# A change to a kernel

A Trainium2 kernel in raw Bass. Each change is traced through the code before it is run; then its result is given, and at the end why.

## The inputs

From the reference program:

~~~python
kernel_name = 'mk_hybrid_d1_jaxref_r8_27fb6d'
~~~

The reference program's inputs, by name, type and shape:

~~~text
L0_attn_a_hidden_states: float32 [2, 512, 512]
L0_attn_a_in_proj_w: float32 [18560, 512]
L0_attn_a_conv_w: float32 [10240, 1, 4]
L0_attn_a_conv_b: float32 [10240]
L0_attn_a_dt_bias: float32 [128]
L0_attn_a_A_log: float32 [128]
L0_attn_a_D: float32 [128]
L0_attn_a_norm_w: float32 [8192]
L0_attn_a_out_proj_w: float32 [512, 8192]
L0_attn_b_weight: float32 [512, 512]
L0_attn_b_mask: int32 [512, 512]
L0_ffn_gate_w: float32 [16, 512]
L0_ffn_w_gate_up: float32 [16, 256, 512]
L0_ffn_w_down: float32 [16, 512, 128]
L0_ffn_shared_w_gate_up: float32 [1024, 512]
L0_ffn_shared_w_down: float32 [512, 512]
~~~

## The kernel

This version passes the check below. Parts that the changes do not touch are left out, as marked.

~~~python
import concourse.bass as bass
from concourse import mybir
from contextlib import ExitStack
TOK, HID = 1024, 512
BATCH = 2
SEQ = TOK // BATCH
HEADS, HD, STATE, GROUPS = 128, 64, 128, 8
DIN = HEADS * HD
GW = DIN // GROUPS
GH = HEADS // GROUPS
TAPS = 4
EPS = 1e-5
P = 128
TT = TOK // P
CH = SEQ // P
KT = HID // P
XT = GW // P
CONV = 2 + XT
EXPERTS, SHARED = 16, 4
BLOCKS = EXPERTS + SHARED
def hybrid_layer(nc, x_d, wconv_d, wgate_d, wout_d, wdt_d, cpar_d, gpar_d, dtb_d, alog_d,
                 wsp_d, mask_d, wr_d, wffn_d, out_d, heads_scratch, rows_scratch):
    f32, f32r, bf16 = mybir.dt.float32, mybir.dt.float32r, mybir.dt.bfloat16
    i32, u32 = mybir.dt.int32, mybir.dt.uint32
    ALU = mybir.AluOpType
    ACT = mybir.ActivationFunctionType
    AX = mybir.AxisListType.X
    ctx = ExitStack()
    with ctx:
        def sb(name, shape, dt=f32):
            return ctx.enter_context(nc.sbuf_tensor(name, shape, dt))
        def sem(name):
            return ctx.enter_context(nc.semaphore(name))
        X = sb("X", [P, TT, HID])
        xh = sb("xh", [P, KT, TOK], f32r)
        xl = sb("xl", [P, KT, TOK], f32r)
        NRAW = 4
# ... lines 38 to 42 left out
        cv = sb("cv", [P, 4, SEQ])
        BT = sb("BT", [P, TOK])
        CT = sb("CT", [P, TOK])
        Bt = sb("Bt", [P, TT, P])
        G = sb("G", [P, TT, P])
        Y = sb("Y", [P, TT, GW])
        xs = sb("xs", [P, 3, CH, P])
        xd = sb("xd", [P, 2, CH - 1, P])
        L = sb("L", [P, 4, SEQ])
        S = sb("S", [P, 2, CH - 1, P])
        yo = sb("yo", [P, CH - 1, P])
        gt = sb("gt", [P, 2, HID])
        junk = sb("junk", [P, 2, HID], bf16)
        hp = sb("hp", [P, TT, 5, GH])
        rows = sb("rows", [P, TOK], bf16)
# ... lines 58 to 60 left out
        pick_last = sb("pick_last", [P, P])
# ... lines 62 to 66 left out
        eps_c = sb("eps_c", [P, 2])
        mv = sb("mv", [P, TT, 2])
        bst = sb("bst", [P, TT, 6])
        sd8 = sb("sd8", [P, TT])
        rs8 = sb("rs8", [P, TT])
# ... lines 72 to 90 left out
        bank = [ctx.enter_context(nc.psum_tensor(f"bank{n}", [P, HID], f32)) for n in range(8)]
        TR, LB, DG, SO = 3, (4, 5), 6, 7
        def b4(n):
            return bank[n][:, :].rearrange("p (a b) -> p a b", a=4)
        Yf = Y[:, :, :].rearrange("p a b -> p (a b)")
        HPW = TT * 5 * GH
        hp_all = Yf[:, 0:GROUPS * HPW].rearrange("p (g t k h) -> p g t k h", g=GROUPS, t=TT, k=5)
        c_hm = Yf[:, GROUPS * HPW:GROUPS * HPW + TOK]
        dt_hm = Yf[:, GROUPS * HPW + TOK:GROUPS * HPW + 2 * TOK]
        v_hm = L[:, 0:2, :].rearrange("p a b -> p (a b)")
        u_hm = L[:, 2:4, :].rearrange("p a b -> p (a b)")
        s_hm = xs[:, 0:2, :, :].rearrange("p a b c -> p (a b c)")
        z_hm = G[:, :, :].rearrange("p a b -> p (a b)")
        p_hm = Bt[:, :, :].rearrange("p a b -> p (a b)")
        scanm = BT[:, 0:SEQ]
        cpart = cv[:, 0:3, :].rearrange("p a b -> p (a b)").bitcast(bf16).rearrange("p (a b) -> p a b", a=3)
        tok_c = CT[:, :].rearrange("p (a b) -> p a b", a=TT)
        wsp = Yf[:, 0:KT * HID].rearrange("p (k n) -> p k n", k=KT)
        mski = Yf[:, KT * HID:2 * KT * HID].rearrange("p (k n) -> p k n", k=KT).bitcast(i32)
        mskf = Yf[:, 2 * KT * HID:3 * KT * HID].rearrange("p (k n) -> p k n", k=KT)
        x_in = [sem(f"x_in{n}") for n in range(4)]
        par_in = sem("par_in")
        dtw_in = sem("dtw_in")
        const_ok = sem("const_ok")
        phase = sem("phase")
        scr_out = sem("scr_out")
        ln_st, ln_mv, ln_sd, ln_rs, ln_xn, ln_tr, ln_hi, ln_lo = (sem("ln_" + n) for n in
            ("st", "mv", "sd", "rs", "xn", "tr", "hi", "lo"))
        dve_self = sem("dve_self")
        act_step, pe_step = sem("act_step"), sem("pe_step")
        pool_self = sem("pool_self")
        NCONV, NGATE = CONV * BATCH, 2 * TT
        NBIG = NCONV + NGATE + TT
        UNITS = XT * BATCH
        PIECES = CONV + 2 * KT + XT
        per = {}
        def counted(name, n):
            s = sem(name)
            per[name] = (s, n)
            return name
# ... lines 131 to 138 left out
        EARLY = 9
# ... lines 140 to 146 left out
        row_mm = counted("row_mm", 2 * UNITS)
        fall_ok = counted("fall_ok", 2 * UNITS)
        decay_ok = counted("decay_ok", 2 * UNITS)
        lg_ok = counted("lg_ok", 2 * UNITS)
        xs_ok = counted("xs_ok", UNITS)
        xd_ok = counted("xd_ok", UNITS)
# ... lines 153 to 156 left out
        off_ok = counted("off_ok", UNITS)
# ... lines 158 to 171 left out
        cpar_in, gpar_in, hp_in, rows_in = sem("cpar_in"), sem("gpar_in"), sem("hp_in"), sem("rows_in")
# ... lines 173 to 190 left out
        FIT = BLOCKS // 2
        def inc(instr, name, n=1):
            instr.then_inc(per[name][0], n)
        def now(eng, name, i, n):
            eng.wait_ge(per[name][0], per[name][1] * (i + 1) + n)
        def before(eng, name, i, n):
            eng.wait_ge(per[name][0], per[name][1] * i + n)
        def credit(eng, names):
            for name in names:
                eng.sem_inc(per[name][0], per[name][1])
        def phase_end(eng, n):
            eng.drain().then_inc(phase, 1)
            eng.wait_ge(phase, 4 * n)
        W_SLOT = [0, 1, 2, 3, 4, 5, 6, 7, 8, 9, 2, 3, 4, 5, 0, 1, 8, 9, 2, 3, 4, 5, 6, 7, 8, 9]
        W_LAST = ([2 * p + 2 for p in range(CONV)] + [NCONV + TT] * KT + [NCONV + 2 * TT] * KT + [NBIG] * XT)
        W_TICK = [0, 0] + [2 * p - 3 for p in range(2, CONV)] + [16, 16, 17, 18, 20, 21, 22, 23] \
            + [28, 29, 30, 31, 32, 33, 36, 36]
        def earlier(slots, p):
            for q in range(p - 1, -1, -1):
                if slots[q] == slots[p]:
                    return q, False
            for q in range(len(slots) - 1, p - 1, -1):
                if slots[q] == slots[p]:
                    return q, True
        def w_slot_free(eng, i, p):
            q, prev = earlier(W_SLOT, p)
            (before if prev else now)(eng, big_mm, i, W_LAST[q])
        R_SLOT = [p % NRAW for p in range(PIECES)]
        R_COUNT = [R_SLOT.count(n) for n in range(NRAW)]
        def raw_arrived(eng, i, p):
            n = R_SLOT[p]
            eng.wait_ge(raw_in[n], (i * R_COUNT[n] + R_SLOT[:p + 1].count(n)) * 16)
        def piece_split(eng, i, p, wait=now):
            if p < PIECES - XT:
                wait(eng, w_lo, i, p + 1)
            else:
                wait(eng, wo_lo, i, p - (PIECES - XT) + 1)
        def big_bank(k):
            return k % 3
        def big_bank_free(eng, i, k):
            q, wait = (k - 3, now) if k >= 3 else (max(q for q in range(NBIG) if q % 3 == k), before)
            if q < NCONV:
                wait(eng, taps, i, 3 * q + 3)
            elif q < NCONV + NGATE:
                wait(eng, gate_ok, i, q - NCONV + 1)
            else:
                wait(eng, res_ok, i, q - NCONV - NGATE + 1)
        TR_ORDER = ["B0", "B1", "G0", "G1"] + [f"x{u}" for u in range(UNITS)] \
            + [f"y{t}.{m}" for t in range(TT) for m in range(2)]
        def tr_done(eng, i, what):
            now(eng, tr_mm, i, TR_ORDER.index(what) + 1)
        def tr_bank_free(eng, i, what):
            n = TR_ORDER.index(what)
            last, wait = (TR_ORDER[n - 1], now) if n else (TR_ORDER[-1], before)
            if last[0] == "B":
                wait(eng, tr_act, i, int(last[1]) + 1)
            elif last[0] == "G":
                wait(eng, g_act, i, int(last[1]) + 1)
            elif last[0] == "x":
                wait(eng, tr_act, i, 2 + int(last[1:]) + 1)
            else:
                t, m = map(int, last[1:].split("."))
                wait(eng, y_lo, i, 2 * t + m + 1)
        def conv_done(eng, i, n):
            if n <= EARLY:
                now(eng, conv_early, i, n)
            else:
                now(eng, conv_late, i, n - EARLY)
        T_B, T_G, T_X, A_, B_, C_, D_ = 4, 6, 8, 9, 10, 11, 11
        def unit(u):
            return u // 2, u % 2
        NORM_AT = NCONV + NGATE + 2
        def y_evac(k):
            first = NCONV + NGATE
            if k == first - 3:
                return [(0, 0)]
            if k == first - 1:
                return [(0, 1)]
            t = k - first
            return [(t, 0), (t, 1)] if 1 <= t < TT else []
        def conv_unit(k):
            return k // 2, k % 2
        def gate_unit(k):
            return (k - NCONV) // TT, (k - NCONV) % TT
        PH_LN0, PH_PREP, PH_MIXER, PH_LN1, PH_FFN1, PH_LN2, PH_SP, PH_LN3, PH_FFN2 = range(1, 10)
        PREP = dict(scan=21, tokc=29, diff=30, tables=32, cend=30, act=38)
        FFN_ORDER = [("gu", 0, 0), ("gu", 0, 1), ("dn", 0, 0), ("gu", 1, 0), ("dn", 0, 1), ("gu", 1, 1),
                     ("dn", 1, 0), ("dn", 1, 1)]
        DN_LAST = (TT, 2 * TT)
        A_LAST = (4, 8, 12, 16)
        def dn_index(a, t):
            return a * TT + t
        block = ctx.enter_context(nc.Block())
        @block.sync
        def _(sp):
            xv = x_d.rearrange("(t p) h -> p t h", p=P)
            for n in range(4):
                sp.dma_start(X[:, 2 * n:2 * n + 2, :], xv[:, 2 * n:2 * n + 2, :]).then_inc(x_in[n], 16)
            sp.dma_start(raw[:, 3, :], wdt_d).then_inc(dtw_in, 16)
            sp.dma_start(dtb[:, :], dtb_d).then_inc(par_in, 16)
            sp.dma_start(alog[:, :], alog_d).then_inc(par_in, 16)
            sp.dma_start(rraw[:, :, :], wr_d).then_inc(rt_in, 16)
            sp.wait_ge(dve_self, 1)
            with sp.Fori(0, GROUPS) as i:
                before(sp, taps, i, 3 * NCONV)
                sp.dma_start(cpar[:, :, :], cpar_d[i]).then_inc(cpar_in, 16)
                before(sp, wo_lo, i, XT)
                before(sp, ydiag_ok, i, UNITS)
                sp.dma_start(gpar[:, :], gpar_d[i]).then_inc(gpar_in, 16)
                for p in range(PIECES):
                    q, prev = earlier(R_SLOT, p)
                    piece_split(sp, i, q, before if prev else now)
                    if p < CONV:
                        src = wconv_d[i, p]
                    elif p < CONV + 2 * KT:
                        src = wgate_d[i, p - CONV]
                    else:
                        src = wout_d[i, p - CONV - 2 * KT]
                    sp.dma_start(raw[:, R_SLOT[p], :], src).then_inc(raw_in[R_SLOT[p]], 16)
            now(sp, w_lo, GROUPS - 1, PIECES - XT)
            now(sp, wo_lo, GROUPS - 1, XT)
            for run in range(2):
                if run == 0:
                    sp.wait_ge(phase, 4 * PH_MIXER)
                    sp.dma_start(wsp, wsp_d.rearrange("k p n -> p k n")).then_inc(sp_in, 16)
                    sp.dma_start(mski, mask_d.rearrange("k p n -> p k n")).then_inc(spm_in, 16)
                with sp.Fori(run * FIT, run * FIT + FIT) as i:
                    for p in range(6):
                        if p < NRAW:
                            before(sp, f_lo, i, {0: 5, 1: 6, 2: 3, 3: 4}[p])
                        else:
                            now(sp, f_lo, i, p - NRAW + 1)
                        sp.dma_start(raw[:, p % NRAW, :], wffn_d[(i - run * FIT) * 6 + p]).then_inc(
                            fraw_in[p % NRAW], 16)
            sp.wait_ge(phase, 4 * PH_FFN2)
            sp.dma_start(out_d.rearrange("(t p) h -> p t h", p=P), X[:, :, :]).then_inc(out_done, 16)
            sp.wait_ge(out_done, 16)
        def fraw_arrived(eng, i, p):
            eng.wait_ge(fraw_in[p % NRAW], 16 * (i * (2 if p % NRAW < 2 else 1) + (2 if p >= NRAW else 1)))
        @block.gpsimd
        def _(pool):
            credit(pool, (w_lo, g_ok, conv_vt, conv_late, xd_ok, y_ok, y_gated, f_lo, a_lo))
            steps = [0]
            def step(instr):
                steps[0] += 1
                instr.then_inc(pool_self, 1)
                pool.wait_ge(pool_self, steps[0])
            step(pool.memset(ident[:, :], 0.0))
            step(pool.affine_select(out=ident[:, :], in_=ident[:, :], compare_op=ALU.not_equal, fill=1.0,
                                    base=0, pattern=[[-1, P]], channel_multiplier=1))
            step(pool.memset(pick_last[:, :], 0.0))
            step(pool.affine_select(out=pick_last[:, :], in_=pick_last[:, :], compare_op=ALU.not_equal,
                                    fill=1.0, base=-(P - 1), pattern=[[0, P]], channel_multiplier=1))
            step(pool.memset(causal[:, :], 1.0))
            step(pool.affine_select(out=causal[:, :], in_=causal[:, :], compare_op=ALU.is_ge, fill=0.0,
                                    base=0, pattern=[[1, P]], channel_multiplier=-1))
            step(pool.memset(rows[:, :], 0.0))
            step(pool.memset(pick_head[:, :, :], 0.0))
            for n in range(3):
                step(pool.affine_select(out=pick_head[:, :, :], in_=pick_head[:, :, :],
                                        compare_op=ALU.not_equal, fill=1.0, base=-n * GH,
                                        pattern=[[-1, GH], [0, P]], channel_multiplier=1))
            step(pool.memset(blocks32[:, :], 0.0))
            for q in range(4):
                step(pool.memset(blocks32[32 * q:32 * q + 32, 32 * q:32 * q + 32], 1.0))
            step(pool.iota(iota_i[:, :], pattern=[[1, EXPERTS]], base=0, channel_multiplier=0))
            step(pool.tensor_copy(iota_f[:, :], iota_i[:, :]))
            step(pool.memset(eps_c[:, 0:1], EPS))
            step(pool.memset(eps_c[:, 1:2], 4 * EPS))
            step(pool.memset(scanm, 1.0))
            step(pool.memset(scanm.rearrange("p (a b) -> p a b", a=CH)[:, :, 0:1], 0.0))
            step(pool.memset(comb[:, EXPERTS:BLOCKS, :], 0.5))
            pool.sem_inc(const_ok, 1)
            phase_end(pool, PH_LN0)
            phase_end(pool, PH_PREP)
            with pool.Fori(0, GROUPS) as i:
                for k in range(NBIG + 4):
                    u = k - (B_ - 1)
                    if 0 <= u < UNITS:
                        pair, b = unit(u)
                        if u == 0:
                            pool.wait_ge(hp_in, 16 * (i + 1))
                        now(pool, tr_act, i, 2 + u + 1)
                        if u >= 2:
# ... lines 375 to 425 left out
                    def w_part(p):
                        now(pool, f_hi, i, p + 1)
                        inc(pool.tensor_tensor(wl[:, p, :], raw[:, p % NRAW, :], wh[:, p, :],
                                               ALU.subtract), f_lo)
                    def a_part(j):
                        now(pool, a_hi, i, j + 1)
                        inc(pool.tensor_tensor(al[:, j % 2, :, :].rearrange("p a b -> p (a b)"),
                                               gt[:, j % 2, :],
                                               ah[:, j % 2, :, :].rearrange("p a b -> p (a b)"),
                                               ALU.subtract), a_lo)
# ... lines 436 to 444 left out
        def _(act):
            credit(act, (w_hi, tap0, conv_th, tr_act, g_act, fall_ok, decay_ok, gate_th, sq_ok, nrm_sd, y_hi, f_hi, f_th, a_hi))
            steps = [0]
            def step(instr):
                steps[0] += 1
                instr.then_inc(act_step, 1)
                return steps[0]
            def layer_norm(n):
                act.wait_ge(ln_mv, TT * (n + 1))
                nc.scalar.activation(sd8[:, :], mv[:, :, 1], ACT.Sqrt, bias=eps_c[:, 0:1]).then_inc(ln_sd, 1)
                for t in range(TT):
                    act.wait_ge(ln_tr, n * TT + t + 1)
                    nc.scalar.activation(xh[:, :, t * P:(t + 1) * P], b4(t), ACT.Copy).then_inc(ln_hi, 1)
            act.wait_ge(const_ok, 1)
            layer_norm(0)
            act.wait_ge(dtw_in, 16)
            nc.scalar.activation(wh[:, 0, :], raw[:, 3, :], ACT.Copy).then_inc(act_step, 1)
            steps[0] += 1
            act.wait_ge(par_in, 32)
            step(nc.scalar.activation(acol[:, 0:1], alog[:, :], ACT.Exp))
            phase_end(act, PH_LN0)
            for b in range(BATCH):
                act.wait_ge(pe_step, b + 1)
                n = step(nc.scalar.activation(v_hm[:, b * SEQ:(b + 1) * SEQ], bank[b][:, :], ACT.Identity,
                                              bias=dtb[:, 0:1]))
            act.wait_ge(act_step, n)
            n = step(nc.scalar.activation(u_hm, v_hm, ACT.Abs))
            act.wait_ge(act_step, n)
            n = step(nc.scalar.activation(u_hm, u_hm, ACT.Exp, scale=-1.0))
            act.wait_ge(dve_self, PREP["tokc"])
            act.wait_ge(pe_step, 4)
            for g in range(GROUPS):
                hs = slice(g * GH, (g + 1) * GH)
                step(nc.scalar.activation(hp_all[:, g, :, 2, :], tok_c[:, :, hs], ACT.Exp))
                for m in range(2):
                    n = step(nc.scalar.activation(hp_all[:, g, 4 * m:4 * m + 4, 4, :], b4(6 + m)[:, :, hs],
                                                  ACT.Exp))
            assert n == PREP["cend"], n
            act.wait_ge(dve_self, PREP["diff"])
            for g in range(GROUPS):
                n = step(nc.scalar.activation(hp_all[:, g, :, 3, :], hp_all[:, g, :, 3, :], ACT.Exp))
            assert n == PREP["act"], n
            act.wait_ge(dve_self, PREP["tables"])
            act.dma_start(heads_scratch.rearrange("g p n -> p g n"),
                          Yf[:, 0:GROUPS * HPW].rearrange("p (g n) -> p g n", g=GROUPS)).then_inc(scr_out, 16)
            for n in range(3):
                for g in range(GROUPS):
                    act.dma_start(rows_scratch[g, n * GH:(n + 1) * GH, :],
                                  cpart[g * GH:(g + 1) * GH, n, :]).then_inc(scr_out, 16)
            act.wait_ge(scr_out, 16 * (1 + 3 * GROUPS))
            phase_end(act, PH_PREP)
            with act.Fori(0, GROUPS) as i:
                before(act, off_ok, i, UNITS)
                before(act, xd_ok, i, UNITS)
                before(act, decay_ok, i, 2 * UNITS)
                act.dma_start(hp[:, :, :, :].rearrange("p a b c -> p (a b c)"),
                              heads_scratch[i]).then_inc(hp_in, 16)
                before(act, row_mm, i, 2 * UNITS)
                act.dma_start(rows[0:3 * GH, :], rows_scratch[i]).then_inc(rows_in, 16)
                for k in range(NBIG + 4):
                    if k - T_G in (1, 2):
                        b = k - T_G - 1
                        tr_done(act, i, f"G{b}")
                        if b == 0:
                            before(act, lg_ok, i, 2 * UNITS)
                        inc(nc.scalar.activation(G[:, b * CH:(b + 1) * CH, :], b4(TR), ACT.Copy,
                                                 scale=0.25), g_act)
                    if k - T_B in (1, 2):
# ... lines 513 to 519 left out
                    if 0 <= u < UNITS:
                        pair, b = unit(u)
                        tr_done(act, i, f"x{u}")
                        if u == 0:
                            before(act, tr_mm, i, len(TR_ORDER))
                            before(act, sq_ok, i, NGATE)
                        inc(nc.scalar.activation(Y[:, b * CH:(b + 1) * CH, pair * P:(pair + 1) * P], b4(TR),
                                                 ACT.Copy, scale=0.5), tr_act)
                    for p in range(PIECES):
                        if W_TICK[p] == k:
# ... lines 530 to 537 left out
                    if k < NCONV:
                        tile, b = conv_unit(k)
                        if k == 0:
                            act.wait_ge(cpar_in, 16 * (i + 1))
                        now(act, big_mm, i, k + 1)
                        if tile >= 2 and k - 4 < 4:
                            before(act, tr_mm, i, TR_ORDER.index(f"x{UNITS - 4 + k - 4}") + 1)
                        elif tile >= 2:
                            tr_done(act, i, f"x{k - 8}")
# ... lines 547 to 565 left out
                    if 0 <= u < UNITS:
                        pair, b = unit(u)
                        for h in range(2):
                            n = 2 * u + h
                            if n == 0:
                                act.wait_ge(hp_in, 16 * (i + 1))
                            now(act, row_mm, i, n + 1)
                            if u >= 2:
# ... lines 574 to 623 left out
            for run in range(2):
                if run == 0:
                    act.wait_ge(sp_ok, 1)
                    for kt in range(KT):
                        nc.scalar.activation(wh[:, 6 + kt, :], wsp[:, kt, :], ACT.Copy).then_inc(sp_ok, 1)
                else:
                    layer_norm(2)
# ... lines 631 to 634 left out
                act.wait_ge(rt_dve, run * 3 + 2)
                nc.scalar.activation(pr[:, :, :], pr[:, :, :], ACT.Exp).then_inc(rt_dve, 1)
                with act.Fori(run * FIT, run * FIT + FIT) as i:
                    def w_part(p):
                        fraw_arrived(act, i, p)
                        e, kind = divmod(p, 3)
                        if kind < 2:
                            before(act, u_mm, i, 2 * e + 2)
                        else:
                            before(act, dn_mm, i, DN_LAST[e])
                        inc(nc.scalar.activation(wh[:, p, :], raw[:, p % NRAW, :], ACT.Copy), f_hi)
# ... lines 646 to 668 left out
        def _(dve):
# ... lines 670 to 672 left out
            def step(instr):
                steps[0] += 1
                instr.then_inc(dve_self, 1)
                dve.wait_ge(dve_self, steps[0])
                return steps[0]
            TS, STT, TTn = nc.vector.tensor_scalar, nc.vector.scalar_tensor_tensor, nc.vector.tensor_tensor
            def layer_norm(n):
                for t in range(TT):
                    if n == 0 and t % 2 == 0:
                        dve.wait_ge(x_in[t // 2], 16)
                    nc.vector.bn_stats(bst[:, t, :], X[:, t, :]).then_inc(ln_st, 1)
                for t in range(TT):
                    dve.wait_ge(ln_st, n * TT + t + 1)
                    nc.vector.bn_aggr(mv[:, t, :], bst[:, t, :]).then_inc(ln_mv, 1)
                dve.wait_ge(ln_sd, n + 1)
                nc.vector.reciprocal(rs8[:, :], sd8[:, :]).then_inc(ln_rs, 1)
                dve.wait_ge(ln_rs, n + 1)
                def lo(t):
                    dve.wait_ge(ln_hi, n * TT + t + 1)
                    TTn(xl[:, :, t * P:(t + 1) * P], b4(t), xh[:, :, t * P:(t + 1) * P],
                        ALU.subtract).then_inc(ln_lo, 1)
                for t in range(TT):
                    if t >= 2:
                        dve.wait_ge(ln_tr, n * TT + t - 1)
                    TS(gt[:, t % 2, :], X[:, t, :], mv[:, t, 0:1], rs8[:, t:t + 1], ALU.subtract,
                       ALU.mult).then_inc(ln_xn, 1)
                    if t >= 1:
                        lo(t - 1)
                lo(TT - 1)
            layer_norm(0)
            dve.wait_ge(act_step, 1)
            step(TTn(wl[:, 0, :], raw[:, 3, :], wh[:, 0, :], ALU.subtract))
            dve.wait_ge(act_step, 2)
            step(TS(acol[:, 1:2], acol[:, 0:1], -1.0, None, ALU.mult))
            phase_end(dve, PH_LN0)
            dve.wait_ge(act_step, 6)
            step(TS(s_hm, u_hm, 2.0, None, ALU.add))
            step(nc.vector.reciprocal(s_hm, s_hm))
            step(TTn(s_hm, s_hm, u_hm, ALU.mult))
            step(TTn(z_hm, s_hm, s_hm, ALU.mult))
            step(TS(p_hm, z_hm, 1.0 / 19, None, ALU.mult))
            for n in range(8, 0, -1):
                step(STT(p_hm, p_hm, 1.0 / (2 * n + 1), z_hm, ALU.add, ALU.mult))
            step(STT(p_hm, p_hm, 1.0, s_hm, ALU.add, ALU.mult))
            step(TS(p_hm, p_hm, 2.0, None, ALU.mult))
            step(STT(dt_hm, v_hm, 0.0, p_hm, ALU.max, ALU.add))
            step(TS(p_hm, dt_hm, acol[:, 1:2], None, ALU.mult))
            for b in range(BATCH):
                step(nc.vector.tensor_tensor_scan(c_hm[:, b * SEQ:(b + 1) * SEQ], scanm,
                                                  p_hm[:, b * SEQ:(b + 1) * SEQ], 0.0, ALU.mult, ALU.add))
            assert steps[0] == PREP["scan"], steps
            step(nc.vector.tensor_copy(cpart[:, 0, :], c_hm))
            step(TTn(s_hm, c_hm, cpart[:, 0, :], ALU.subtract))
            step(nc.vector.tensor_copy(cpart[:, 1, :], s_hm))
            step(TTn(z_hm, s_hm, cpart[:, 1, :], ALU.subtract))
            step(nc.vector.tensor_copy(cpart[:, 2, :], z_hm))
            dve.wait_ge(pe_step, 3)
            for m in range(2):
                step(nc.vector.tensor_copy(tok_c[:, 4 * m:4 * m + 4, :], b4(2 + m)))
            for m in range(2):
                for g in range(GROUPS):
                    hs = slice(g * GH, (g + 1) * GH)
                    nc.vector.tensor_copy(hp_all[:, g, 4 * m:4 * m + 4, 0, :], b4(2 + m)[:, :, hs])
                    last = nc.vector.tensor_copy(hp_all[:, g, 4 * m:4 * m + 4, 1, :], b4(4 + m)[:, :, hs])
            step(last)
            assert steps[0] == PREP["tokc"], steps
            dve.wait_ge(act_step, PREP["cend"])
            for g in range(GROUPS):
                for m in range(2):
                    last = TTn(hp_all[:, g, 4 * m:4 * m + 4, 3, :], b4(6 + m)[:, :, g * GH:(g + 1) * GH],
                               tok_c[:, 4 * m:4 * m + 4, g * GH:(g + 1) * GH], ALU.subtract)
            step(last)
            assert steps[0] == PREP["diff"], steps
            dve.wait_ge(act_step, PREP["act"])
            step(TTn(hp_all[:, :, :, 3, :].rearrange("p g t h -> p (g t) h"),
                     hp_all[:, :, :, 3, :].rearrange("p g t h -> p (g t) h"),
                     hp_all[:, :, :, 1, :].rearrange("p g t h -> p (g t) h"), ALU.mult))
            step(TS(hp_all[:, :, :, 2, :].rearrange("p g t h -> p (g t) h"),
                    hp_all[:, :, :, 2, :].rearrange("p g t h -> p (g t) h"), 0.5, None, ALU.mult))
            assert steps[0] == PREP["tables"], steps
            phase_end(dve, PH_PREP)
            with dve.Fori(0, GROUPS) as i:
                for k in range(NBIG + 4):
# ... lines 756 to 833 left out
                    if 0 <= u < UNITS:
                        pair, b = unit(u)
                        now(dve, tr_act, i, 2 + u + 1)
                        if u == 0:
                            dve.wait_ge(hp_in, 16 * (i + 1))
                        if u >= 3:
                            now(dve, diag_mm, i, u - 2)
# ... lines 841 to 871 left out
            for run in range(2):
                if run == 0:
                    dve.wait_ge(sp_in, 16)
                    dve.wait_ge(spm_in, 16)
                    step(nc.vector.tensor_copy(mskf, mski))
                    step(nc.vector.tensor_reduce(
                        msum[:, :, :].rearrange("p k n -> p (k n)"),
                        mskf.rearrange("p k (n b) -> p (k n) b", b=32), axis=AX, op=ALU.add))
                    dve.wait_ge(pe_step, 5)
                    step(TS(mon[:, :, :].rearrange("p k n -> p (k n)"), bank[7][:, 0:KT * HID // 32], 0.0,
                            None, ALU.is_gt))
                    wv = wsp.rearrange("p k (n b) -> p (k n) b", b=32)
                    TTn(wv, wv, mon[:, :, :].rearrange("p k n -> p (k n)").unsqueeze(2)
                        .to_broadcast([P, KT * HID // 32, 32]), ALU.mult).then_inc(sp_ok, 1)
                    for kt in range(KT):
                        dve.wait_ge(sp_ok, 2 + kt)
                        TTn(wl[:, 6 + kt, :], wsp[:, kt, :], wh[:, 6 + kt, :], ALU.subtract)
                    dve.wait_ge(rt_in, 16)
                    step(nc.vector.tensor_copy(rh[:, :, :], rraw[:, :, :]))
                    step(TTn(rl[:, :, :], rraw[:, :, :], rh[:, :, :], ALU.subtract))
                else:
                    layer_norm(2)
                    phase_end(dve, PH_LN2)
                    for t in range(TT):
                        dve.wait_ge(pe_step, 6 + t)
                        last = TTn(X[:, t, :], X[:, t, :], bank[t][:, :], ALU.add)
                    phase_end(dve, PH_SP)
                    layer_norm(3)
                    phase_end(dve, PH_LN3)
                for b in range(BATCH):
                    dve.wait_ge(rt_mm, run * BATCH + b + 1)
                    nc.vector.tensor_copy(gt[0:EXPERTS, b, :], bank[6 + b][0:EXPERTS, :]).then_inc(rt_out, 1)
                dve.wait_ge(rt_tr, run + 1)
                lg = bank[5][:, 0:TT * EXPERTS].rearrange("p (t e) -> p t e", e=EXPERTS)
                nc.vector.tensor_reduce(r8[:, :], lg, axis=AX, op=ALU.max).then_inc(rt_dve, 1)
                dve.wait_ge(rt_dve, run * 3 + 1)
                TTn(pr[:, :, :], lg, r8[:, :].unsqueeze(2).to_broadcast([P, TT, EXPERTS]),
                    ALU.subtract).then_inc(rt_dve, 1)
                dve.wait_ge(rt_dve, run * 3 + 3)
                step(nc.vector.tensor_reduce(r8[:, :], pr[:, :, :], axis=AX, op=ALU.add))
# ... lines 912 to 959 left out
        def _(pe):
            mm = nc.tensor.matmul
            credit(pe, (big_mm, tr_mm, row_mm, st_mm, off_mm, diag_mm, out_half, g_mm, u_mm, dn_mm))
            def three(out, hi, lo, w_hi_, w_lo_, first, last, data_left):
                pairs = ((hi, w_hi_), (hi, w_lo_), (lo, w_hi_)) if data_left else \
                    ((w_hi_, hi), (w_hi_, lo), (w_lo_, hi))
                for n, (l, r) in enumerate(pairs):
                    got = mm(out, l, r, start=first and n == 0, stop=last and n == 2)
                return got
            def layer_norm(n):
                for t in range(TT):
                    pe.wait_ge(ln_xn, n * TT + t + 1)
                    for kt in range(KT):
                        last = nc.tensor.transpose(b4(t)[:, kt, :], gt[:, t % 2, kt * P:(kt + 1) * P],
                                                   ident[:, :])
                    last.then_inc(ln_tr, 1)
            pe.wait_ge(const_ok, 1)
            layer_norm(0)
            phase_end(pe, PH_LN0)
            for b in range(BATCH):
                for kt in range(KT):
                    last = three(bank[b][:, :], xh[:, kt, b * SEQ:(b + 1) * SEQ], xl[:, kt, b * SEQ:(b + 1) * SEQ],
                                 wh[:, 0, kt * P:(kt + 1) * P], wl[:, 0, kt * P:(kt + 1) * P],
                                 kt == 0, kt == KT - 1, False)
                last.then_inc(pe_step, 1)
            pe.wait_ge(dve_self, PREP["scan"])
            for n, src in enumerate((c_hm, dt_hm)):
                for t in range(TT):
                    last = nc.tensor.transpose(b4(2 + 2 * n + t // 4)[:, t % 4, :], src[:, t * P:(t + 1) * P],
                                               ident[:, :])
            last.then_inc(pe_step, 1)
            pe.wait_ge(dve_self, PREP["tokc"])
            for t in range(TT):
                last = mm(b4(6 + t // 4)[:, t % 4, :], pick_last[:, :], tok_c[:, t, :], start=True, stop=True)
            last.then_inc(pe_step, 1)
            phase_end(pe, PH_PREP)
            with pe.Fori(0, GROUPS) as i:
                def y_transpose(t, m):
                    now(pe, y_gated, i, TT * m + t + 1)
                    tr_bank_free(pe, i, f"y{t}.{m}")
                    for j in range(4):
                        col = m * HID + j * P
                        last = nc.tensor.transpose(b4(TR)[:, j, :], Y[:, t, col:col + P], ident[:, :])
                    inc(last, tr_mm)
                for k in range(NBIG):
# ... lines 1005 to 1041 left out
                    if 0 <= u < UNITS:
                        pair, b = unit(u)
                        if u == 0:
                            pe.wait_ge(rows_in, 16 * (i + 1))
                        for h in range(2):
                            n = 2 * u + h
# ... lines 1048 to 1125 left out
            for run in range(2):
                if run == 0:
                    pe.wait_ge(dve_self, PREP["tables"] + 2)
                    mm(bank[7][:, 0:KT * HID // 32], blocks32[:, :], msum[:, :, :].rearrange("p k n -> p (k n)"),
                       start=True, stop=True).then_inc(pe_step, 1)
                    pe.wait_ge(dve_self, PREP["tables"] + 5)
                else:
                    layer_norm(2)
                    phase_end(pe, PH_LN2)
                    for t in range(TT):
                        for kt in range(KT):
                            last = three(bank[t][:, :], xh[:, kt, t * P:(t + 1) * P], xl[:, kt, t * P:(t + 1) * P],
                                         wh[:, 6 + kt, :], wl[:, 6 + kt, :], kt == 0, kt == KT - 1, True)
                        last.then_inc(pe_step, 1)
                    phase_end(pe, PH_SP)
                    layer_norm(3)
# ... lines 1142 to 1190 left out
def kernel(**inputs):
# ... lines 1192 to 1195 left out
    def contraction_first(w):
        return w.T.reshape(w.shape[1] // P, P, w.shape[0]).transpose(1, 0, 2)
# ... lines 1198 to 1202 left out
    def by_group(b, c, xx):
        tail = b.shape[1:]
        return np.concatenate([b.reshape(GROUPS, 1, P, *tail), c.reshape(GROUPS, 1, P, *tail),
                               xx.reshape(GROUPS, XT, P, *tail)], axis=1)
# ... lines 1207 to 1232 left out
    aps = [nc.dram_tensor(k + "_d", v.shape, mybir.dt.from_np(v.dtype), kind="ExternalInput").ap()
           for k, v in arrays.items()]
    out = nc.dram_tensor("out", (TOK, HID), mybir.dt.float32, kind="ExternalOutput").ap()
    heads = nc.dram_tensor("heads_scratch", (GROUPS, P, TT * 5 * GH), mybir.dt.float32, kind="Internal").ap()
    rows = nc.dram_tensor("rows_scratch", (GROUPS, 3 * GH, TOK), mybir.dt.bfloat16, kind="Internal").ap()
# ... lines 1238 to 1241 left out
~~~

## The check

Each version is built for the chip and then run in the instruction-level simulator with its race detector on. The run must end, and the outputs must be finite and agree with the reference within bounds. A version can fail by a data race, a semaphore race, a deadlock, NaN or inf, wrong values, a read of memory that it has not written, or a refusal by the build. The simulator fills memory that was never written with NaN and refuses most reads of bytes that still belong to an earlier tile.

## Change 1, to the kernel above

~~~diff
--- before.py
+++ after.py
@@ -18,6 +18,8 @@
 CONV = 2 + XT
 EXPERTS, SHARED = 16, 4
 BLOCKS = EXPERTS + SHARED
+LOG1P = (1.0, -0.49999905, 0.33330005, -0.24954559, 0.19678117, -0.15311863, 0.10614265, -0.057064202,
+         0.019907162, -0.0032563785)
 def hybrid_layer(nc, x_d, wconv_d, wgate_d, wout_d, wdt_d, cpar_d, gpar_d, dtb_d, alog_d,
                  wsp_d, mask_d, wr_d, wffn_d, out_d, heads_scratch, rows_scratch):
     f32, f32r, bf16 = mybir.dt.float32, mybir.dt.float32r, mybir.dt.bfloat16
@@ -104,7 +106,12 @@
         p_hm = Bt[:, :, :].rearrange("p a b -> p (a b)")
         scanm = BT[:, 0:SEQ]
         cpart = cv[:, 0:3, :].rearrange("p a b -> p (a b)").bitcast(bf16).rearrange("p (a b) -> p a b", a=3)
-        tok_c = CT[:, :].rearrange("p (a b) -> p a b", a=TT)
+        def table(k, m=None):
+            if m is None:
+                return hp_all[:, :, :, k, :].rearrange("p g t h -> p (g t) h")
+            return hp_all[:, :, m * CH:(m + 1) * CH, k, :].rearrange("p g t h -> p t g h")
+        def heads_bank(n):
+            return bank[n][:, :].rearrange("p (t g h) -> p t g h", t=CH, g=GROUPS)
         wsp = Yf[:, 0:KT * HID].rearrange("p (k n) -> p k n", k=KT)
         mski = Yf[:, KT * HID:2 * KT * HID].rearrange("p (k n) -> p k n", k=KT).bitcast(i32)
         mskf = Yf[:, 2 * KT * HID:3 * KT * HID].rearrange("p (k n) -> p k n", k=KT)
@@ -113,7 +120,8 @@
         dtw_in = sem("dtw_in")
         const_ok = sem("const_ok")
         phase = sem("phase")
-        scr_out = sem("scr_out")
+        parts_ok = sem("parts_ok")
+        scr_rows, scr_heads = sem("scr_rows"), sem("scr_heads")
         ln_st, ln_mv, ln_sd, ln_rs, ln_xn, ln_tr, ln_hi, ln_lo = (sem("ln_" + n) for n in
             ("st", "mv", "sd", "rs", "xn", "tr", "hi", "lo"))
         dve_self = sem("dve_self")
@@ -273,7 +281,7 @@
         def gate_unit(k):
             return (k - NCONV) // TT, (k - NCONV) % TT
         PH_LN0, PH_PREP, PH_MIXER, PH_LN1, PH_FFN1, PH_LN2, PH_SP, PH_LN3, PH_FFN2 = range(1, 10)
-        PREP = dict(scan=21, tokc=29, diff=30, tables=32, cend=30, act=38)
+        PREP = dict(dt=13, scan=16, tokc=18, diff=20, tables=22, cend=11, act=12)
         FFN_ORDER = [("gu", 0, 0), ("gu", 0, 1), ("dn", 0, 0), ("gu", 1, 0), ("dn", 0, 1), ("gu", 1, 1),
                      ("dn", 1, 0), ("dn", 1, 1)]
         DN_LAST = (TT, 2 * TT)
@@ -298,6 +306,16 @@
                 before(sp, ydiag_ok, i, UNITS)
                 sp.dma_start(gpar[:, :], gpar_d[i]).then_inc(gpar_in, 16)
                 for p in range(PIECES):
+                    if p == 6:
+                        sp.wait_ge(scr_heads, 16)
+                        before(sp, off_ok, i, UNITS)
+                        before(sp, xd_ok, i, UNITS)
+                        before(sp, fall_ok, i, 2 * UNITS)
+                        sp.dma_start(hp[:, :, :, :].rearrange("p a b c -> p (a b c)"),
+                                     heads_scratch[i]).then_inc(hp_in, 16)
+                        sp.wait_ge(scr_rows, 48)
+                        before(sp, row_mm, i, 2 * UNITS)
+                        sp.dma_start(rows[0:3 * GH, :], rows_scratch[i]).then_inc(rows_in, 16)
                     q, prev = earlier(R_SLOT, p)
                     piece_split(sp, i, q, before if prev else now)
                     if p < CONV:
@@ -335,9 +353,12 @@
                 steps[0] += 1
                 instr.then_inc(pool_self, 1)
                 pool.wait_ge(pool_self, steps[0])
+            step(pool.memset(eps_c[:, 0:1], EPS))
+            step(pool.memset(eps_c[:, 1:2], 4 * EPS))
             step(pool.memset(ident[:, :], 0.0))
             step(pool.affine_select(out=ident[:, :], in_=ident[:, :], compare_op=ALU.not_equal, fill=1.0,
                                     base=0, pattern=[[-1, P]], channel_multiplier=1))
+            pool.sem_inc(const_ok, 1)
             step(pool.memset(pick_last[:, :], 0.0))
             step(pool.affine_select(out=pick_last[:, :], in_=pick_last[:, :], compare_op=ALU.not_equal,
                                     fill=1.0, base=-(P - 1), pattern=[[0, P]], channel_multiplier=1))
@@ -355,13 +376,19 @@
                 step(pool.memset(blocks32[32 * q:32 * q + 32, 32 * q:32 * q + 32], 1.0))
             step(pool.iota(iota_i[:, :], pattern=[[1, EXPERTS]], base=0, channel_multiplier=0))
             step(pool.tensor_copy(iota_f[:, :], iota_i[:, :]))
-            step(pool.memset(eps_c[:, 0:1], EPS))
-            step(pool.memset(eps_c[:, 1:2], 4 * EPS))
             step(pool.memset(scanm, 1.0))
             step(pool.memset(scanm.rearrange("p (a b) -> p a b", a=CH)[:, :, 0:1], 0.0))
             step(pool.memset(comb[:, EXPERTS:BLOCKS, :], 0.5))
-            pool.sem_inc(const_ok, 1)
             phase_end(pool, PH_LN0)
+            pool.wait_ge(dve_self, PREP["scan"])
+            for n, (op, out_, args) in enumerate((
+                    (pool.tensor_copy, cpart[:, 0, :], (c_hm,)),
+                    (pool.tensor_tensor, s_hm, (c_hm, cpart[:, 0, :], ALU.subtract)),
+                    (pool.tensor_copy, cpart[:, 1, :], (s_hm,)),
+                    (pool.tensor_tensor, z_hm, (s_hm, cpart[:, 1, :], ALU.subtract)),
+                    (pool.tensor_copy, cpart[:, 2, :], (z_hm,)))):
+                op(out_, *args).then_inc(parts_ok, 1)
+                pool.wait_ge(parts_ok, n + 1)
             phase_end(pool, PH_PREP)
             with pool.Fori(0, GROUPS) as i:
                 for k in range(NBIG + 4):
@@ -471,36 +498,26 @@
             n = step(nc.scalar.activation(u_hm, v_hm, ACT.Abs))
             act.wait_ge(act_step, n)
             n = step(nc.scalar.activation(u_hm, u_hm, ACT.Exp, scale=-1.0))
+            act.wait_ge(pe_step, 3)
+            for m in range(2):
+                step(nc.scalar.activation(table(1, m), heads_bank(4 + m), ACT.Copy))
             act.wait_ge(dve_self, PREP["tokc"])
-            act.wait_ge(pe_step, 4)
-            for g in range(GROUPS):
-                hs = slice(g * GH, (g + 1) * GH)
-                step(nc.scalar.activation(hp_all[:, g, :, 2, :], tok_c[:, :, hs], ACT.Exp))
-                for m in range(2):
-                    n = step(nc.scalar.activation(hp_all[:, g, 4 * m:4 * m + 4, 4, :], b4(6 + m)[:, :, hs],
-                                                  ACT.Exp))
+            step(nc.scalar.activation(table(2), table(0), ACT.Exp))
+            act.wait_ge(pe_step, 5)
+            for m in range(2):
+                n = step(nc.scalar.activation(table(4, m), heads_bank(6 + m), ACT.Exp))
             assert n == PREP["cend"], n
             act.wait_ge(dve_self, PREP["diff"])
-            for g in range(GROUPS):
-                n = step(nc.scalar.activation(hp_all[:, g, :, 3, :], hp_all[:, g, :, 3, :], ACT.Exp))
+            n = step(nc.scalar.activation(table(3), table(3), ACT.Exp))
             assert n == PREP["act"], n
+            act.wait_ge(parts_ok, 5)
+            for n in range(3):
+                act.dma_start(rows_scratch[:, n * GH:(n + 1) * GH, :], cpart[:, n, :]).then_inc(scr_rows, 16)
             act.wait_ge(dve_self, PREP["tables"])
             act.dma_start(heads_scratch.rearrange("g p n -> p g n"),
-                          Yf[:, 0:GROUPS * HPW].rearrange("p (g n) -> p g n", g=GROUPS)).then_inc(scr_out, 16)
-            for n in range(3):
-                for g in range(GROUPS):
-                    act.dma_start(rows_scratch[g, n * GH:(n + 1) * GH, :],
-                                  cpart[g * GH:(g + 1) * GH, n, :]).then_inc(scr_out, 16)
-            act.wait_ge(scr_out, 16 * (1 + 3 * GROUPS))
+                          Yf[:, 0:GROUPS * HPW].rearrange("p (g n) -> p g n", g=GROUPS)).then_inc(scr_heads, 16)
             phase_end(act, PH_PREP)
             with act.Fori(0, GROUPS) as i:
-                before(act, off_ok, i, UNITS)
-                before(act, xd_ok, i, UNITS)
-                before(act, decay_ok, i, 2 * UNITS)
-                act.dma_start(hp[:, :, :, :].rearrange("p a b c -> p (a b c)"),
-                              heads_scratch[i]).then_inc(hp_in, 16)
-                before(act, row_mm, i, 2 * UNITS)
-                act.dma_start(rows[0:3 * GH, :], rows_scratch[i]).then_inc(rows_in, 16)
                 for k in range(NBIG + 4):
                     if k - T_G in (1, 2):
                         b = k - T_G - 1
@@ -521,6 +538,7 @@
                         pair, b = unit(u)
                         tr_done(act, i, f"x{u}")
                         if u == 0:
+                            act.wait_ge(scr_heads, 16)
                             before(act, tr_mm, i, len(TR_ORDER))
                             before(act, sq_ok, i, NGATE)
                         inc(nc.scalar.activation(Y[:, b * CH:(b + 1) * CH, pair * P:(pair + 1) * P], b4(TR),
@@ -540,6 +558,8 @@
                         if k == 0:
                             act.wait_ge(cpar_in, 16 * (i + 1))
                         now(act, big_mm, i, k + 1)
+                        if k == 4:
+                            act.wait_ge(scr_rows, 48)
                         if tile >= 2 and k - 4 < 4:
                             before(act, tr_mm, i, TR_ORDER.index(f"x{UNITS - 4 + k - 4}") + 1)
                         elif tile >= 2:
@@ -692,12 +712,13 @@
                     TTn(xl[:, :, t * P:(t + 1) * P], b4(t), xh[:, :, t * P:(t + 1) * P],
                         ALU.subtract).then_inc(ln_lo, 1)
                 for t in range(TT):
+                    if t >= 4:
+                        dve.wait_ge(ln_tr, n * TT + t - 3)
+                    TS(cv[:, t % 4, :], X[:, t, :], mv[:, t, 0:1], rs8[:, t:t + 1], ALU.subtract,
+                       ALU.mult).then_inc(ln_xn, 1)
                     if t >= 2:
-                        dve.wait_ge(ln_tr, n * TT + t - 1)
-                    TS(gt[:, t % 2, :], X[:, t, :], mv[:, t, 0:1], rs8[:, t:t + 1], ALU.subtract,
-                       ALU.mult).then_inc(ln_xn, 1)
-                    if t >= 1:
-                        lo(t - 1)
+                        lo(t - 2)
+                lo(TT - 2)
                 lo(TT - 1)
             layer_norm(0)
             dve.wait_ge(act_step, 1)
@@ -706,49 +727,28 @@
             step(TS(acol[:, 1:2], acol[:, 0:1], -1.0, None, ALU.mult))
             phase_end(dve, PH_LN0)
             dve.wait_ge(act_step, 6)
-            step(TS(s_hm, u_hm, 2.0, None, ALU.add))
-            step(nc.vector.reciprocal(s_hm, s_hm))
-            step(TTn(s_hm, s_hm, u_hm, ALU.mult))
-            step(TTn(z_hm, s_hm, s_hm, ALU.mult))
-            step(TS(p_hm, z_hm, 1.0 / 19, None, ALU.mult))
-            for n in range(8, 0, -1):
-                step(STT(p_hm, p_hm, 1.0 / (2 * n + 1), z_hm, ALU.add, ALU.mult))
-            step(STT(p_hm, p_hm, 1.0, s_hm, ALU.add, ALU.mult))
-            step(TS(p_hm, p_hm, 2.0, None, ALU.mult))
+            step(TS(p_hm, u_hm, LOG1P[-1], None, ALU.mult))
+            for coefficient in reversed(LOG1P[:-1]):
+                step(STT(p_hm, p_hm, coefficient, u_hm, ALU.add, ALU.mult))
             step(STT(dt_hm, v_hm, 0.0, p_hm, ALU.max, ALU.add))
+            assert steps[0] == PREP["dt"], steps
             step(TS(p_hm, dt_hm, acol[:, 1:2], None, ALU.mult))
             for b in range(BATCH):
                 step(nc.vector.tensor_tensor_scan(c_hm[:, b * SEQ:(b + 1) * SEQ], scanm,
                                                   p_hm[:, b * SEQ:(b + 1) * SEQ], 0.0, ALU.mult, ALU.add))
             assert steps[0] == PREP["scan"], steps
-            step(nc.vector.tensor_copy(cpart[:, 0, :], c_hm))
-            step(TTn(s_hm, c_hm, cpart[:, 0, :], ALU.subtract))
-            step(nc.vector.tensor_copy(cpart[:, 1, :], s_hm))
-            step(TTn(z_hm, s_hm, cpart[:, 1, :], ALU.subtract))
-            step(nc.vector.tensor_copy(cpart[:, 2, :], z_hm))
-            dve.wait_ge(pe_step, 3)
+            dve.wait_ge(pe_step, 4)
             for m in range(2):
-                step(nc.vector.tensor_copy(tok_c[:, 4 * m:4 * m + 4, :], b4(2 + m)))
+                step(nc.vector.tensor_copy(table(0, m), heads_bank(2 + m)))
+            assert steps[0] == PREP["tokc"], steps
+            dve.wait_ge(pe_step, 5)
             for m in range(2):
-                for g in range(GROUPS):
-                    hs = slice(g * GH, (g + 1) * GH)
-                    nc.vector.tensor_copy(hp_all[:, g, 4 * m:4 * m + 4, 0, :], b4(2 + m)[:, :, hs])
-                    last = nc.vector.tensor_copy(hp_all[:, g, 4 * m:4 * m + 4, 1, :], b4(4 + m)[:, :, hs])
-            step(last)
-            assert steps[0] == PREP["tokc"], steps
+                step(TTn(table(3, m), heads_bank(6 + m), table(0, m), ALU.subtract))
+            assert steps[0] == PREP["diff"], steps
             dve.wait_ge(act_step, PREP["cend"])
-            for g in range(GROUPS):
-                for m in range(2):
-                    last = TTn(hp_all[:, g, 4 * m:4 * m + 4, 3, :], b4(6 + m)[:, :, g * GH:(g + 1) * GH],
-                               tok_c[:, 4 * m:4 * m + 4, g * GH:(g + 1) * GH], ALU.subtract)
-            step(last)
-            assert steps[0] == PREP["diff"], steps
+            step(TS(table(2), table(2), 0.5, None, ALU.mult))
             dve.wait_ge(act_step, PREP["act"])
-            step(TTn(hp_all[:, :, :, 3, :].rearrange("p g t h -> p (g t) h"),
-                     hp_all[:, :, :, 3, :].rearrange("p g t h -> p (g t) h"),
-                     hp_all[:, :, :, 1, :].rearrange("p g t h -> p (g t) h"), ALU.mult))
-            step(TS(hp_all[:, :, :, 2, :].rearrange("p g t h -> p (g t) h"),
-                    hp_all[:, :, :, 2, :].rearrange("p g t h -> p (g t) h"), 0.5, None, ALU.mult))
+            step(TTn(table(3), table(3), table(1), ALU.mult))
             assert steps[0] == PREP["tables"], steps
             phase_end(dve, PH_PREP)
             with dve.Fori(0, GROUPS) as i:
@@ -877,7 +877,7 @@
                     step(nc.vector.tensor_reduce(
                         msum[:, :, :].rearrange("p k n -> p (k n)"),
                         mskf.rearrange("p k (n b) -> p (k n) b", b=32), axis=AX, op=ALU.add))
-                    dve.wait_ge(pe_step, 5)
+                    dve.wait_ge(pe_step, 6)
                     step(TS(mon[:, :, :].rearrange("p k n -> p (k n)"), bank[7][:, 0:KT * HID // 32], 0.0,
                             None, ALU.is_gt))
                     wv = wsp.rearrange("p k (n b) -> p (k n) b", b=32)
@@ -893,7 +893,7 @@
                     layer_norm(2)
                     phase_end(dve, PH_LN2)
                     for t in range(TT):
-                        dve.wait_ge(pe_step, 6 + t)
+                        dve.wait_ge(pe_step, 7 + t)
                         last = TTn(X[:, t, :], X[:, t, :], bank[t][:, :], ALU.add)
                     phase_end(dve, PH_SP)
                     layer_norm(3)
@@ -970,7 +970,7 @@
                 for t in range(TT):
                     pe.wait_ge(ln_xn, n * TT + t + 1)
                     for kt in range(KT):
-                        last = nc.tensor.transpose(b4(t)[:, kt, :], gt[:, t % 2, kt * P:(kt + 1) * P],
+                        last = nc.tensor.transpose(b4(t)[:, kt, :], cv[:, t % 4, kt * P:(kt + 1) * P],
                                                    ident[:, :])
                     last.then_inc(ln_tr, 1)
             pe.wait_ge(const_ok, 1)
@@ -982,15 +982,16 @@
                                  wh[:, 0, kt * P:(kt + 1) * P], wl[:, 0, kt * P:(kt + 1) * P],
                                  kt == 0, kt == KT - 1, False)
                 last.then_inc(pe_step, 1)
-            pe.wait_ge(dve_self, PREP["scan"])
-            for n, src in enumerate((c_hm, dt_hm)):
+            for src, first, ready in ((dt_hm, 4, PREP["dt"]), (c_hm, 2, PREP["scan"])):
+                pe.wait_ge(dve_self, ready)
                 for t in range(TT):
-                    last = nc.tensor.transpose(b4(2 + 2 * n + t // 4)[:, t % 4, :], src[:, t * P:(t + 1) * P],
+                    last = nc.tensor.transpose(b4(first + t // CH)[:, t % CH, :], src[:, t * P:(t + 1) * P],
                                                ident[:, :])
-            last.then_inc(pe_step, 1)
+                last.then_inc(pe_step, 1)
             pe.wait_ge(dve_self, PREP["tokc"])
             for t in range(TT):
-                last = mm(b4(6 + t // 4)[:, t % 4, :], pick_last[:, :], tok_c[:, t, :], start=True, stop=True)
+                last = mm(heads_bank(6 + t // CH)[:, t % CH, :, :], pick_last[:, :], hp_all[:, :, t, 0, :],
+                          start=True, stop=True)
             last.then_inc(pe_step, 1)
             phase_end(pe, PH_PREP)
             with pe.Fori(0, GROUPS) as i:
~~~

### Trace

1. The hunks, in order.
   - `LOG1P` table added.
   - `tok_c` (in CT) becomes `table` and `heads_bank` views.
   - `scr_out` becomes `parts_ok`, `scr_rows`, `scr_heads`.
   - PREP constants are renumbered.
   - SP loads `hp` and `rows` at piece 6.
   - Pool sets `eps_c` and `ident` first, raises `const_ok` early, and later splits `c_hm` into `cpart`.
   - ACT prep uses wide operations on banks 4 to 7, `rows_scratch` takes three DMAs, and the final DMA wait is gone.
   - ACT mixer gains waits before the Y and `cv` writes.
   - `layer_norm` stages in `cv` (4 slots) instead of `gt` (2).
   - DVE prep has a polynomial and new table steps.
   - `pe_step` waits move by one.
   - PE transposes dt first, then c, and its last matmuls read `hp_all`.

2. Polynomial. `TS(p_hm, u_hm, LOG1P[-1]...)` and nine `STT` steps give the sum of c_k·u^k. At u = 1 the ten coefficients add to 0.693147, which is ln 2. Values hold.

3. Counters. ACT: wh 1, acol 2, v 3 and 4, Abs 5, Exp 6, table 1 gives 7 and 8, table 2 gives 9, table 4 gives 10 and 11 = cend, table 3 gives 12 = act. DVE: 2 after LN0, TS 3, STT to 12, dt 13, TS 14, scans 15 and 16, table 0 gives 17 and 18, difference 19 and 20, halving 21, product 22. PE: 2, dt 3, c 4, last-row matmuls 5, block mask 6, then `7 + t`. All agree with PREP and the changed waits.

4. Early `const_ok`. Its LN0 users need `ident` and `eps_c`, both stepped before the increment. `pick_last` and `scanm` are used after `phase_end` of LN0, where Pool drains after all its memsets. Closed.

5. `cv` staging. At t = 4 DVE waits `ln_tr >= n*8+1`, the transpose of tile 0, before writing slot 0. At t = 7 it waits for 4, the transpose of tile 3. PE reads `cv[:, t % 4]` after `ln_xn`. `lo` runs for 0 to 5 inside the loop, then 6 and 7. Pool writes `cpart` over `cv` only after the LN0 phase and scan. Closed.

6. Pool's split. `c_hm` is complete at `dve_self` 16. The five operations are chained by `parts_ok` 1 to 5, all on SBUF. `s_hm` and `z_hm` no longer have a DVE user. The three row DMAs wait for `parts_ok` 5. Closed.

7. Do the new DMAs map correctly? `rows_scratch[:, n*GH:(n+1)*GH, :]` is [8, 16, 1024] and `cpart[:, n, :]` is [128, 1024]. Both walk g, h, token, with 131072 elements. The SBUF partition stays in dim 0. Whether the builder accepts unequal rank with equal count is not printed, so a small refusal risk stays open.

8. DMAs left in flight past PH_PREP. The heads DMA reads Yf 0 to 5119; ACT's first Y evacuation waits `scr_heads >= 16`. The row DMAs read `cv` 0 to 2; ACT waits `scr_rows >= 48` at k = 4, the first x tile. Three DMAs share that semaphore, but 48 is its full total, so no partial completion can meet it. The hidden tap lines for B and C are assumed by neither side; the printed slot waits start at `tile >= 2`.

9. Could SP deadlock at p = 6? In group 0 it needs ACT's prep only, and ACT's prep needs no piece. In group 1 it waits for off, xd and fall of group 0, whose pieces have all been issued. Group 7 is the same with group 6. ACT needs `hp` from tick 9, and SP reaches p = 6 after the splits of pieces 0 and 1, at tick 0. No cycle. `fall_ok` replaces `decay_ok` as the guard for ACT's `hp` reads; the lines that would decide this are hidden. `hp_in` grows by 16 per group after the preceding consumers' counters.

10. Table views. For m = 1, `table(k, 1)` takes t 4 to 7 with strides t 80, g 640, h 1: three free dimensions, 512 elements. `heads_bank(7)` has 4 × 8 × 16 in the same order. The matmul's moving operand `hp_all[:, :, t, 0, :]` has 128 elements, into 128 columns. Each table-0 value is written before `tokc` 18, which PE and ACT wait for.

11. Who touches each PSUM bank in prep, and when? PE writes 4 and 5 (dt) until `pe_step` 3, then 2 and 3 until 4, then 6 and 7 until 5. ACT reads 4 and 5 after 3 while DVE reads 2 and 3 after 4: separate banks. Are the readers of 6 and 7 separate too?

12. ACT runs `act.wait_ge(pe_step, 5)` and then `activation(table(4, m), heads_bank(6 + m), ACT.Exp)`. DVE runs `dve.wait_ge(pe_step, 5)` and then `TTn(table(3, m), heads_bank(6 + m), table(0, m), ALU.subtract)`. Both start with m = 0, bank 6, all 128 partitions, and go on to bank 7. The old DVE code put `dve.wait_ge(act_step, PREP["cend"])` before this subtraction, so ACT had finished with the banks. That wait now stands after both subtractions, before the halving of table 2. Nothing orders the two pairs: ACT's next DVE wait is `diff`, after its reads, and DVE's next ACT wait is cend, after its own.

13. Do the streams meet in time? ACT's only work before its wait is one Exp of 1024 elements, about a microsecond, beside eight fp32 matmuls on PE. If PE ends last, both engines are released by the same increment and read bank 6 together. If ACT ends last, the overlap can still fall on either bank. The Trainium skill's PSUM page says ScalarE and VectorE on one bank and quadrant at once raise `PSUM_COLLISION`, reads against reads included, with wrong data returned. The outputs, tables 4 and 3, are disjoint, so only the bank is contested.

14. Weighing. Counters, polynomial, staging buffers and deferred DMA waits hold on the printed lines. The unordered ACT and DVE reads of banks 6 and 7 are the one visible fault, likely on the natural schedule. Second is the unequal-rank DMA, and third the hidden `hp` guard. The remaining doubt is whether the detector counts two reads as a bank conflict. The forecast is a PSUM bank conflict in the prep phase.

Verdict before the run: it fails with a data race (chance of passing: 42 in 100).

### Result

The version failed with a data race.

~~~text
PsumBankConflict: PSUM bank conflict (core 0): Activation READ(bank6) and the earlier DVE READ(bank6) both use PSUM bank 6, partitions 0-31, and nothing orders them: the earlier instruction is DVE instruction #52 and engine Activation is only synchronized with DVE instructions through #51.
Prior Instruction I-2613 : DVE TensorTensor wait:S[pe_step]>=5 out=[dt.float32@Y_set+48:[[8192, 128], [80, 4], [640, 8], [1, 16]]] in=[dt.float32@bank6_set:[[512, 128], [1, 512]], dt.float32@Y_set:[[8192, 128], [80, 4], [640, 8], [1, 16]]] op=AluOpType.subtract  update:S[dve_self]++1
Current Instruction I-1103 : ACT Activation wait:S[pe_step]>=5 out=[dt.float32@Y_set+64:[[8192, 128], [80, 4], [640, 8], [1, 16]]] in=[dt.float32@bank6_set:[[512, 128], [1, 512]], 0, 1, 0] func=ActivationFunctionType.Exp  update:S[act_step]++1
~~~

## Trying a fix

Step 12 found this fault: I-2613, the DVE subtraction, and I-1103, the ACT `Exp`, both wait only for `pe_step` 5 and read bank 6. DVE needs `cend`, `act_step` 11, before its first subtraction; this also covers bank 7.

~~~diff
--- before.py
+++ after.py
@@ -743,8 +743,8 @@
             assert steps[0] == PREP["tokc"], steps
             dve.wait_ge(pe_step, 5)
+            dve.wait_ge(act_step, PREP["cend"])
             for m in range(2):
                 step(TTn(table(3, m), heads_bank(6 + m), table(0, m), ALU.subtract))
             assert steps[0] == PREP["diff"], steps
-            dve.wait_ge(act_step, PREP["cend"])
             step(TS(table(2), table(2), 0.5, None, ALU.mult))
             dve.wait_ge(act_step, PREP["act"])
~~~

DVE now reads banks 6 and 7 only after both ACT reads have completed. ACT reaches 11 from `tokc` and `pe_step` 5 alone, so no cycle forms, and no count changes. The halving keeps its order after `table(2)`. The remaining risk is a fault in the mixer that the early stop hid, such as `fall_ok` in place of `decay_ok` for `hp`, where the readers are left out. Chance of passing: 80 in 100.

The patched version passed the check.

The run confirms that ordering both ACT reads before both DVE subtractions removes the conflict on banks 6 and 7 in the simulator; no chip run of the patched version is shown. The patch cures the fault by restoring the old place of one wait. It gives up DVE's subtraction from bank 6 while ACT reads bank 7. A wait for `diff` before ACT's `table(4, m)` reads would order the same banks the other way.

## Why change 1 failed

Two engines on one PSUM bank and quadrant must be ordered, reads included. The rule comes from the message and the Trainium skill's PSUM page. Before the change, `dve.wait_ge(act_step, PREP["cend"])` stood ahead of the subtractions from `b4(6 + m)` and protected them. That page reports status 1004 and wrong read data on trn2, so an overlap would harm a chip; no chip run is shown.

The trace in hindsight. Step 12 decided it, by setting the two `pe_step` 5 waits side by side and noting that `cend` had moved behind the subtractions; step 11 led there. Recounted: `diff` 20, `cend` 11, the coefficient sum 0.693147, and 5120 columns of Yf all hold. The result settles step 14's doubt whether the detector counts two reads as a bank conflict, and step 7's doubt whether the unequal-rank DMA builds. Step 9's `fall_ok` guard rested on hidden lines; the patched version keeps it and passed the simulator, which settles nothing about a chip.

To carry over. When a change moves a cross-engine wait in code where two engines access one PSUM bank and quadrant, check that each pair of their accesses is still ordered, reads against reads included. A shared wait on the PE producer orders neither reader against the other.
